# A change to a kernel

A Trainium2 kernel in Tile for eight cores. Each change is traced through the code before it is run; then its result is given, and at the end why.

## The inputs

From the reference program:

~~~python
kernel_name = 'mk_adj_preln_d2_adj_r2_e70964'
_drawn_inputs = setup_float32
def setup_float32(seed: int=0):
    np.random.seed(seed)
    _w = jnp.asarray
    def _rec_inputs():
        import jax
        import jax.numpy as jnp
        _gk = jax.random.key(0)
        x = -0.0005207 + 1.001 * jax.random.normal(jax.random.fold_in(_gk, 1), (4096, 128), jnp.float32)
        _a = jax.random.bernoulli(jax.random.fold_in(_gk, 2), 0.00195312, (4096, 4096))
        _a = jnp.logical_or(_a, jnp.swapaxes(_a, -1, -2))
        _a = jnp.logical_or(_a, jnp.eye(4096, dtype=bool))
        _af = _a.astype(jnp.float32)
        _af = _af * jax.random.uniform(jax.random.fold_in(_gk, 3), (4096, 4096), jnp.float32, 0.05, 2.05)
        adj = _af
        return (x, adj)
    x, adj = _rec_inputs()
    def _L0_gnn_setup():
        import jax, jax.numpy as jnp
        import numpy as np
        N = 4096
        D = 128
        CUTOFF = 1.0
        MU = 1.0
        SIGMA = 0.5
        def sensitivity(r, mu, sigma):
            return jnp.exp(-(1.0 / r - 1.0 / mu) ** 2 / (2.0 * sigma * sigma))
        key = jax.random.key(0)
        k_z, k_d, k_w = jax.random.split(key, 3)
        z = jax.random.normal(k_z, (N, D), dtype=jnp.float32)
        dist_matrix = jax.random.uniform(k_d, (N, N), dtype=jnp.float32) * 2.0 + 0.05
        W = jax.random.normal(k_w, (D, D), dtype=jnp.float32)
        B = jnp.zeros((D,), dtype=jnp.float32)
        return {'z': z, 'dist_matrix': dist_matrix, 'W': W, 'B': B}
    _L0_gnn_all = _L0_gnn_setup()
    _L0_gnn_in = {k: v for k, v in _L0_gnn_all.items() if k in ('W', 'B')}
    del _L0_gnn_all
    def _L1_gnn_setup():
        import jax, jax.numpy as jnp
        import numpy as np
        N = 4096
        D_IN = 128
        D_OUT = 128
        key = jax.random.key(0)
        k1, k2, k3 = jax.random.split(key, 3)
        x = jax.random.normal(k1, (N, D_IN), dtype=jnp.float32)
        adj = jax.random.uniform(k2, (N, N), dtype=jnp.float32)
        W = jax.random.normal(k3, (D_OUT, D_IN), dtype=jnp.float32) * (1.0 / np.sqrt(D_IN))
        return {'x': x, 'adj': adj, 'W': W}
    _L1_gnn_all = _L1_gnn_setup()
    _L1_gnn_in = {k: v for k, v in _L1_gnn_all.items() if k in ('W',)}
    del _L1_gnn_all
    return {'x': x, 'adj': adj, 'L0_gnn_W': _L0_gnn_in['W'], 'L0_gnn_B': _L0_gnn_in['B'], 'L1_gnn_W': _L1_gnn_in['W']}
def setup_float32(seed=0):
    import zlib
    import numpy as np
    out = dict(_drawn_inputs(seed))
    spreads = {'L0_gnn_B': (0.0, 0.435)}
    factors = {}
    for name, (base, spread) in spreads.items():
        noise = np.random.default_rng([zlib.crc32(name.encode()), seed]).standard_normal(out[name].shape)
        drawn = base * np.exp(spread * noise) if base else spread * noise
        out[name] = jnp.asarray(drawn.astype(out[name].dtype))
    for name, factor in factors.items():
        out[name] = (out[name] * factor).astype(out[name].dtype)
    return out
def setup_inputs():
    return {k: jnp.asarray(v).astype(jnp.bfloat16) for k, v in setup_float32(0).items()}
~~~

## The kernel

This version passes the check below.

~~~python
import math
from contextlib import ExitStack
import concourse.bass as bass
from concourse import mybir
from concourse.libnrt import get_dma_mask_from_physical, logical_to_physical_core_id
BF = mybir.dt.bfloat16
F16 = mybir.dt.float16
F32 = mybir.dt.float32
I16 = mybir.dt.int16
U16 = mybir.dt.uint16
AF = mybir.ActivationFunctionType
OP = mybir.AluOpType
ET = mybir.EngineType
ALL = [list(range(8))]
CH = 4
NCH = 8
W = CH * 512
EPS = 1e-5
GSCALE = math.sqrt(math.pi) / 2.0
ONE = 0x3F80
LOW = 0x3E00
PIECES = ((0, 1), (2, 3))
EARLY = (1, 1, 1)
PAIRS = (0, 1)
ORDER = """
    heat:T heat:T d0:V heat:T heat:T a0:V heat:T stats:V heat:T p0:G heat:T d1:V deg1:T rs:A a1:V
    heat:T ln0:A hn:V heat:T p1:G deg2:T ex0:A d2:V a2:V deg0:T hT:A ia01:G p2:V ln1:A hm:T d3:V
    deg3:T ia00:V ex1:A a3:V heat:T q2:G sq0:A d4:V deg4:T ia11_0:G ia10_0:V a4:V heat:T heat:T p3:V
    ln2:A p4:G eg0:A d5:V deg5:T a5:V heat:T q3:V heat:T p5:G q4:V ex2:A d6:V deg6:T msg:A a6:V
    ln3:A heat:T ln4:A heat:T p6:V q5:G ex3:A deg7:T d7:V ex4:A q6:V ip3_0:G ln5:A a7:V heat:T ln6:A
    heat:T p7:V rdy:G ex5:A heat:T heat:T ex6:A q7:V heat:T ip2_0:V ln7:A ip6_1:G ia31_0:V arrive:D
    heat:T dsb:V ex7:A heat:T ia30_0:V ip6_0:G dct:T ia20_0:V ia11_1:V ia21_0:V g1_0:A ia61_0:G
    ia60_0:V ip5_1:V ip4_0:V ip7_0:V g23_0:A ip4_1:G m1_0:T ia40_0:V ia71_0:V m0:T ia70_0:V ia41_0:G
    ip5_0:V ia10_1:V g67_0:A ip2_1:V m23_0:T ia50_0:G ia51_0:V ip3_1:V ia41_1:V heat:T ia61_1:V
    ia21_1:G dcc:V g45_0:A ip7_1:V m67_0:T ia20_1:V diag:G ia60_1:V ia31_1:V heat:T ia51_1:V
    ia30_1:V ia71_1:G g1_1:A m45_0:T ia50_1:V xT:V g23_1:A dinv:G heat:T xa:V ia70_1:V xm:T heat:T
    ia40_1:G xb:V heat:T g67_1:A vm:T m1_1:T xt:V xp:G m23_1:T xz:V g45_1:A m67_1:T o:T m45_1:T
"""
def input_shard_spec():
    rows = ("core_a", "core_b", "hbm")
    return {"x": (rows, None), "adj": (rows, None)}
def kernel(tc, ins, outs):
    nc = tc.nc
    x, adj, w0, b0, w1 = (ins[k] for k in ("x", "adj", "L0_gnn_W", "L0_gnn_B", "L1_gnn_W"))
    out = outs[0]
    V, S, G, T = nc.vector, nc.scalar, nc.gpsimd, nc.tensor
    with (
        tc.sbuf_pool(name="sb", bufs=1) as sb,
        tc.sbuf_pool(name="wk", bufs=2) as wk,
        tc.psum_pool(name="pa", bufs=1) as pa,
        tc.psum_pool(name="pm", bufs=2) as pm,
        tc.psum_pool(name="pl", bufs=1) as pl,
        tc.manual_schedule(engines={ET.Activation, ET.DVE, ET.PE, ET.Pool, ET.SP}),
        ExitStack() as stack,
    ):
        msg_all = sb.tile([128, 8, 4, 128], BF, name="msg_all")
        z_all = [sb.tile([128, 8, 128], BF, name=f"z_all{b}") for b in range(4)]
        o_all = [sb.tile([128, 8, len(g), 128], BF, name=f"o_all{q}") for q, g in enumerate(PIECES)]
        shared = [msg_all[:]] + [z[:] for z in z_all] + [o[:] for o in o_all]
        xn = sb.tile([128, 4, 128], BF, name="xn")
        at_all = sb.tile([128, NCH * W + 512], BF, name="at_all")
        at = [at_all[:, c * W:(c + 1) * W].rearrange("p (k i) -> p k i", k=CH) for c in range(NCH)]
        w0s = sb.tile([128, 128], BF, name="w0s")
        w1s = sb.tile([128, 128], BF, name="w1s")
        b0s = sb.tile([1, 128], BF, name="b0s")
        S.dma_start(out=xn[:], in_=x[:, :].rearrange("(b p) d -> p b d", p=128))
        S.preload_act_table_set("natural_log_exp_and_others")
        flips = []
        for c in range(NCH):
            flips.append(nc.sync.dma_start_transpose(out=at[c], in_=adj[:, c * 512:(c + 1) * 512]))
            if c == 4:
                nc.sync.dma_start(out=w0s[:], in_=w0[:, :])
                nc.sync.dma_start(out=b0s[:], in_=b0[:].rearrange("(o d) -> o d", o=1))
        nc.sync.dma_start(out=w1s[:], in_=w1[:, :])
        pid = G.partition_id()
        ident = sb.tile([128, 128], BF, name="ident")
        G.memset(ident[:], 1.0)
        G.affine_select(out=ident[:], in_=ident[:], compare_op=OP.is_equal, fill=0.0, base=0, pattern=[[-1, 128]], channel_multiplier=1)
        ident32 = sb.tile([128, 128], F32, name="ident32")
        G.tensor_copy(ident32[:], ident[:])
        cmat = sb.tile([128, 128], BF, name="cmat")
        V.memset(cmat[:], 0.0)
        ones = sb.tile([128, 128], BF, name="ones")
        V.memset(ones[:], 1.0)
        mean_bf = sb.tile([128, 1], BF, name="mean_bf")
        V.memset(mean_bf[:], 1.0 / 128)
        mean_f = sb.tile([128, 1], F32, name="mean_f")
        V.memset(mean_f[:], 1.0 / 128)
        bias = sb.tile([128, 4], F32, name="bias")
        V.memset(bias[:, 0:1], -math.sqrt(2.0))
        V.memset(bias[:, 1:2], -1.0)
        V.memset(bias[:, 2:3], -math.log(GSCALE))
        V.memset(bias[:, 3:4], -2.0 - math.log(GSCALE))
        half = sb.tile([128, 4], F32, name="half")
        V.memset(half[:], -0.5)
        st = sb.tile([128, 4, 6], F32, name="st")
        mv = sb.tile([128, 4, 2], F32, name="mv")
        rs = sb.tile([128, 4], F32, name="rs")
        hn = sb.tile([128, 4, 128], BF, name="hn")
        hT = sb.tile([128, 4, 128], BF, name="hT")
        msg = sb.tile([128, 4, 128], BF, name="msg")
        xT = sb.tile([128, 512], BF, name="xT")
        w1T = sb.tile([128, 128], BF, name="w1T")
        dsb = sb.tile([128, 512], F32, name="dsb")
        dc = sb.tile([128, 8], F32, name="dc")
        dinv = sb.tile([128, 4], F32, name="dinv")
        deg_ps = pa.tile([128, 512], F32, name="deg_ps", tag="deg")
        agg_ps = [pa.tile([128, 256], F32, name=f"agg_ps{h}", tag=f"agg{h}") for h in range(2)]
        p1s, p2s, lns, vs, ips = ({} for _ in range(5))
        aa = sb.tile([128, NCH, CH, 512], BF, name="aa")
        hps, mps, dcp = [], [], []
        link = {}
        heat = pl.tile([128, 512], F32, name="heat", tag="l2")
        def warm(n):
            for _ in range(n):
                T.matmul(heat[:], lhsT=ident[:], rhs=ident[:, None, :].broadcast_to([128, 4, 128]), start=True, stop=True)
        def evac(E, out, in_, relu=False):
            if E is S:
                S.activation(out=out, in_=in_, func=AF.Relu) if relu else S.copy(out, in_)
            elif relu:
                V.tensor_scalar(out=out, in0=in_, scalar1=0.0, scalar2=None, op0=OP.max)
            else:
                V.tensor_copy(out, in_)
        def exchange(dst, src, k, how):
            cc, sems = link["cc"], link["sems"]
            cc.remote_dma_broadcast_einops(dst[:], src, remote_sem=sems[k], repeat=how)
            cc.wait_inc(sems[k], 16, acquire=[dst[:]])
        warm(8)
        xps = []
        def t_stats(E):
            xps.append(pl.tile([128, 4, 128], BF, name="xps", tag="l0"))
            for b in range(4):
                T.transpose(xps[0][:, b, :], xn[:, b, :], ident[:])
            warm(2)
            for b in range(4):
                V.bn_stats(out=st[:, b, :], in_=xn[:, b, :])
            for b in range(4):
                V.bn_aggr(out=mv[:, b, :], in_=st[:, b, :])
            V.tensor_scalar(out=rs[:], in0=mv[:, :, 1], scalar1=EPS, scalar2=None, op0=OP.add)
        def t_rs(E):
            S.activation(out=rs[:], in_=rs[:], func=AF.Ln)
            S.activation(out=rs[:], in_=rs[:], func=AF.Exp, scale=-0.5)
        def t_hn(E):
            for b in range(4):
                V.tensor_scalar(out=hn[:, b, :], in0=xn[:, b, :], scalar1=mv[:, b, 0:1], scalar2=rs[:, b:b + 1], op0=OP.subtract, op1=OP.mult)
            V.tensor_scalar(out=cmat[:], in0=ident[:], scalar1=-1.0 / 128, scalar2=None, op0=OP.add)
            hps.append(pm.tile([128, 4, 128], BF, name="hps", tag="m"))
            for b in range(4):
                T.transpose(hps[0][:, b, :], hn[:, b, :], ident[:])
        def t_hT(E):
            evac(E, hT[:], hps[0][:], relu=True)
        def t_msg(E):
            evac(E, msg[:], mps[0][:])
        def t_xT(E):
            evac(E, xT[:], xps[0][:].rearrange("p b d -> p (b d)"))
        def t_rdy(E):
            cc = link["cc"] = stack.enter_context(tc.collective(replica_groups=ALL, shared_outs=shared, sems=9))
            link["sems"] = cc.sems
            for sig in cc.barrier_signals:
                for f in flips:
                    tc.add_manual_dep(sig, f.ins.name, mybir.DependencyInfo(mybir.DependencyClass.Sync, mybir.DependencyReason.DATA), reason="transposes first")
            exchange(msg_all, msg[:], 0, "R p b d -> S p R b d")
        def own(b):
            return slice(256 * (b // 2) + b % 2, 256 * (b // 2) + 256, 2)
        wpp = []
        def t_dsb(E):
            V.tensor_scalar(out=dsb[:], in0=deg_ps[:], scalar1=1.0, scalar2=None, op0=OP.add)
        def t_dct(E):
            wpp.append(pl.tile([128, 128], BF, name="wps", tag="l1"))
            T.transpose(wpp[0][:], w1s[:], ident[:])
            dcp.append(pm.tile([128, 8], F32, name="dc_ps", tag="m"))
            dc_ps = dcp[0]
            for b in range(4):
                T.matmul(dc_ps[:, b:b + 1], lhsT=dsb[:, b * 128:(b + 1) * 128], rhs=mean_f[:], start=True, stop=True)
            for b in range(4):
                T.matmul(dc_ps[:, 4 + b:5 + b], lhsT=dsb[:, own(b)], rhs=mean_f[:], start=True, stop=True)
        def t_dcc(E):
            V.tensor_copy(w1T[:], wpp[0][:])
            V.tensor_copy(dc[:], dcp[0][:])
        def t_hm(E):
            mps.append(pm.tile([128, 4, 128], F32, name="mps", tag="m"))
            for b in range(4):
                T.matmul(mps[0][:, b, :], lhsT=hT[:, b, :], rhs=w0s[:], start=True, stop=False)
                T.matmul(mps[0][:, b, :], lhsT=ones[0:1, :], rhs=b0s[:], start=False, stop=True)
        def t_d(E, c):
            d = aa[:, c]
            if E is S:
                S.activation(out=d.bitcast(I16), in_=at[c].bitcast(I16), func=AF.Copy, bias=-float(ONE))
            else:
                V.tensor_scalar(out=d.bitcast(I16), in0=at[c].bitcast(I16), scalar1=-ONE, scalar2=None, op0=OP.add)
        tally = []
        def t_deg(E, c):
            for k in range(CH):
                tally.append(k)
                T.matmul(deg_ps[:], lhsT=ones[:], rhs=at[c][:, k, :], start=len(tally) == 1, stop=len(tally) == CH * NCH)
        def t_a(E, c):
            a = aa[:, c]
            V.tensor_scalar(out=a.bitcast(U16), in0=a.bitcast(U16), scalar1=0x10000 + LOW - ONE, scalar2=ONE - 0x10000, op0=OP.max, op1=OP.add)
        def t_p(E, c):
            p1 = p1s[c] = wk.tile([128, 2, 512], F16, name="p1", bufs=8)
            E.tensor_tensor(out=p1[:], in0=aa[:, c, 0:2, :], in1=aa[:, c, 2:4, :], op=OP.mult)
        def t_q(E, c):
            p2 = p2s[c] = wk.tile([128, 512], F16, name="p2", bufs=8)
            E.tensor_tensor(out=p2[:], in0=p1s[c][:, 0, :], in1=p1s[c][:, 1, :], op=OP.mult)
        def t_ln(E, c):
            if c in PAIRS:
                ln = lns[c] = wk.tile([128, 2, 512], F32, name="lnp", bufs=1)
                S.activation(out=ln[:], in_=p1s[c][:], func=AF.Ln)
            else:
                ln = lns[c] = wk.tile([128, 512], F32, name="ln", bufs=2)
                S.activation(out=ln[:], in_=p2s[c][:], func=AF.Ln)
        def t_ex(E, c):
            if c in PAIRS:
                v = ips[c] = wk.tile([128, 2, 512], F16, name="ip", bufs=8)
            else:
                v = vs[c] = wk.tile([128, 512], F16, name="v", bufs=8)
            S.activation(out=v[:], in_=lns[c][:], func=AF.Exp, scale=-1.0)
        def cols(h):
            return slice(0, 512) if h is None else slice(256 * h, 256 * h + 256)
        def size(h):
            return 512 if h is None else 256
        def t_ip(E, c, h=None):
            if c not in ips:
                ips[c] = wk.tile([128, 2, 512], F16, name="ip", bufs=8)
            i = cols(h)
            E.tensor_tensor(out=ips[c][:, :, i], in0=vs[c][:, None, i].broadcast_to([128, 2, size(h)]), in1=p1s[c][:, :, i], op=OP.mult)
        def t_ia(E, c, t, h=None):
            i = cols(h)
            a = aa[:, c, (t if c in PAIRS else 1 - t)::2, i]
            E.tensor_tensor(out=a.bitcast(F16), in0=ips[c][:, t, None, i].broadcast_to([128, 2, size(h)]), in1=a, op=OP.mult)
        def t_g(E, cs, h=None):
            g = aa[:, cs[0]:cs[-1] + 1:max(1, cs[-1] - cs[0]), :, cols(h)]
            S.activation(out=g, in_=g.bitcast(F16), func=AF.Derivative_Erf, scale=math.sqrt(2.0), bias=bias[:, 0:1])
        def t_sq(E, c):
            u = aa[:, c].bitcast(F16)
            if E is S:
                S.activation(out=u, in_=u, func=AF.Square, bias=bias[:, 1:2])
            else:
                V.tensor_scalar(out=u, in0=u, scalar1=-1.0, scalar2=None, op0=OP.add)
                V.tensor_tensor(out=u, in0=u, in1=u, op=OP.mult)
        def t_eg(E, c):
            S.activation(out=aa[:, c], in_=aa[:, c].bitcast(F16), func=AF.Exp, scale=-2.0, bias=bias[:, 2:3])
        count = [0, 0]
        def gather(cs, h):
            for e in (0, 1) if h is None else (h,):
                for c in cs:
                    for k in range(CH):
                        count[e] += 1
                        T.matmul(agg_ps[e][:], lhsT=msg_all[:, c, (k + 2) % CH, :], rhs=aa[:, c, k, cols(e)], start=count[e] == 1, stop=count[e] == CH * NCH)
        x1b = sb.tile([128, 512], BF, name="x1b")
        xcb = sb.tile([128, 256], BF, name="xcb")
        sq1 = sb.tile([128, 512], BF, name="sq1")
        h1 = sb.tile([128, 512], BF, name="h1")
        tt = [sb.tile([128, 2], F32, name=f"t{q}") for q in range(2)]
        ss = [sb.tile([128, 2], F32, name=f"s{q}") for q in range(2)]
        z = [sb.tile([128, 128], BF, name=f"z{b}") for b in range(4)]
        xc = {}
        def chain_a(q):
            i = cols(q)
            V.scalar_tensor_tensor(out=x1b[:, i], in0=agg_ps[q][:], scalar=GSCALE, in1=xT[:, i], op0=OP.mult, op1=OP.add)
        def chain_m(q):
            i = cols(q)
            for j in range(1 + q):
                xc[q, j] = pm.tile([128, 256], F32, name=f"xc{q}{j}", tag="m")
                T.matmul(xc[q, j][:], lhsT=cmat[:], rhs=x1b[:, i], start=True, stop=True)
        def chain_b(q):
            i = cols(q)
            if q == 0:
                V.tensor_copy(xcb[:], xc[0, 0][:])
                V.tensor_tensor(out=sq1[:, i], in0=xcb[:], in1=xcb[:], op=OP.mult)
                V.tensor_scalar(out=h1[:, i], in0=xcb[:], scalar1=0.0, scalar2=None, op0=OP.max)
            else:
                S.activation(out=sq1[:, i], in_=xc[1, 0][:], func=AF.Square)
                V.tensor_scalar(out=h1[:, i], in0=xc[1, 1][:], scalar1=0.0, scalar2=None, op0=OP.max)
        zps, vps = {}, {}
        def chain_v(q, between=lambda: None):
            var_ps = vps[q] = pm.tile([128, 2], F32, name=f"var{q}", tag="m")
            z_ps = zps[q] = pm.tile([128, 2, 128], F32, name=f"zp{q}", tag="m")
            for b in range(2):
                T.matmul(var_ps[:, b:b + 1], lhsT=sq1[:, 256 * q + 128 * b:256 * q + 128 * b + 128], rhs=mean_bf[:], start=True, stop=True)
            between()
            for b in range(2):
                T.matmul(z_ps[:, b, :], lhsT=h1[:, 256 * q + 128 * b:256 * q + 128 * b + 128], rhs=w1T[:], start=True, stop=True)
        def chain_c(q):
            V.scalar_tensor_tensor(out=tt[q][:], in0=vps[q][:], scalar=EPS, in1=dc[:, 2 * q:2 * q + 2], op0=OP.add, op1=OP.mult)
        def chain_d(q):
            if q == 0:
                G.tensor_tensor(out=ss[q][:], in0=tt[q][:], in1=half[:, 0:2], op=OP.pow)
            else:
                S.activation(out=tt[q][:], in_=tt[q][:], func=AF.Ln)
                S.activation(out=ss[q][:], in_=tt[q][:], func=AF.Exp, scale=-0.5)
        def chain_e(q):
            for j in range(2):
                b = 2 * q + j
                V.tensor_scalar(out=z[b][:], in0=zps[q][:, j, :], scalar1=ss[q][:, j:j + 1], scalar2=None, op0=OP.mult)
                exchange(z_all[b], z[b][:], 1 + b, "R p d -> S p R d")
        x1n = []
        def residual(q):
            if q == 0:
                x1n.append(pa.tile([128, 4, 128], BF, name="x1n", tag="deg"))
            for b in (2 * q, 2 * q + 1):
                T.transpose(x1n[0][:, b, :], x1b[:, own(b)], ident[:])
        def t_diag(E):
            diag = at_all[:, bass.ds(pid * W, W + 512)].rearrange("p (k i) -> p k i", k=CH)[:, :, 0:128]
            G.tensor_tensor(out=diag, in0=diag, in1=ident[:, None, :].broadcast_to([128, CH, 128]), op=OP.add)
        def t_dinv(E):
            G.tensor_tensor(out=dinv[:], in0=dc[:, 4:8], in1=half[:], op=OP.pow)
        o_ps = []
        blocks = [(k, b) for k in (0, 1) for b in range(4)] + [(k, b) for g in ((0, 1), (2, 3)) for k in (2, 3) for b in g]
        def spread(n):
            if not o_ps:
                o_ps.extend(pl.tile([128, 128], F32, name=f"o_ps{b}", tag=f"l{b}") for b in range(3))
                o_ps.append(pa.tile([128, 128], F32, name="o_ps3", tag="agg0"))
            for _ in range(n):
                k, b = blocks.pop(0)
                for c in range(8):
                    T.matmul(o_ps[b][:], lhsT=at[c][:, k, own(b)], rhs=z_all[k][:, c, :], start=(k == 0 and c == 0), stop=(k == 3 and c == 7))
        plain = {
            "stats": t_stats, "rs": t_rs, "hn": t_hn, "hT": t_hT, "msg": t_msg, "xT": t_xT, "rdy": t_rdy,
            "dsb": t_dsb, "dcc": t_dcc, "diag": t_diag, "dinv": t_dinv,
            "dct": t_dct, "hm": t_hm, "arrive": lambda E: None,
            "xm": lambda E: chain_m(0), "vm": lambda E: chain_v(0), "xa": lambda E: chain_a(0), "xb": lambda E: chain_b(0), "xt": lambda E: chain_c(0),
            "xp": lambda E: chain_d(0), "xz": lambda E: (chain_e(0), residual(0)),
        }
        chunked = {"d": t_d, "deg": t_deg, "a": t_a, "p": t_p, "q": t_q, "ln": t_ln, "ex": t_ex, "sq": t_sq, "eg": t_eg}
        for word in ORDER.split():
            name, eng = word.split(":")
            E = {"V": V, "A": S, "G": G, "T": T, "D": None}[eng]
            body, _, tail = name.partition("_")
            kind = body.rstrip("0123456789")
            num = [int(ch) for ch in body[len(kind):]]
            h = int(tail) if tail else None
            if kind == "heat":
                warm(1)
            elif kind == "o":
                spread(1)
            elif kind == "m":
                gather(num, h)
            elif kind in plain:
                plain[kind](E)
            elif kind == "ia":
                t_ia(E, *num, h)
            elif kind == "ip":
                t_ip(E, *num, h)
            elif kind == "g":
                t_g(E, num, h)
            else:
                chunked[kind](E, *num)
        S.preload_act_table_set("natural_log_exp_and_others")
        chain_a(1)
        spread(EARLY[0])
        chain_m(1)
        chain_b(1)
        spread(EARLY[1])
        chain_v(1, lambda: spread(EARLY[2]))
        chain_c(1)
        chain_d(1)
        chain_e(1)
        spread(len(blocks) - 8)
        residual(1)
        spread(8)
        where = {b: (q, j) for q, g in enumerate(PIECES) for j, b in enumerate(g)}
        for b in range(4):
            rl = wk.tile([128, 128], F32, name="rl")
            S.activation(out=rl[:], in_=o_ps[b][:], func=AF.Relu, scale=dinv[:, b:b + 1])
            q, j = where[b]
            V.tensor_tensor(out=o_all[q][:, 0, j], in0=rl[:], in1=x1n[0][:, b, :], op=OP.add)
        orow = out[:, :].rearrange("(r g p b) d -> g p r b d", r=8, g=2, b=2)
        cc, sems = link["cc"], link["sems"]
        for arm in tc.SwitchCoreId([ET.Pool, ET.SP], n=256):
            base = arm.logical - arm.logical % 8
            phys = [logical_to_physical_core_id(base + r, arm.node_id_4) for r in range(8)]
            me = arm.logical % 8
            for k in range(4) if me else ():
                q, j = where[k]
                slot = 5 + 2 * q + me // 4
                cc.remote_dma(
                    o_all[q][:, me, j],
                    o_all[q][:, 0, j],
                    remote_sem=sems[slot],
                    pid=phys[0] % 8,
                    routing_id=arm.pa.rid,
                    dma_engine_mask=get_dma_mask_from_physical(phys[me], phys[0]),
                )
            if me == 0:
                count = [get_dma_mask_from_physical(p, phys[0]).bit_count() for p in phys]
                for q in range(2):
                    for k, ranks in enumerate((slice(0, 4), slice(4, 8))):
                        cc.wait_inc(sems[5 + 2 * q + k], 2 * sum(count[max(1, 4 * k):4 * k + 4]), acquire=[o_all[q][:, ranks]])
                        nc.sync.dma_start(out=orow[q][:, ranks], in_=o_all[q][:, ranks])
~~~

## The check

Each version is built for the chip and then run in the instruction-level simulator with its race detector on. The run must end, and the outputs must be finite and agree with the reference within bounds. A version can fail by a data race, a semaphore race, a deadlock, NaN or inf, wrong values, a read of memory that it has not written, or a refusal by the build. The simulator fills memory that was never written with NaN and refuses most reads of bytes that still belong to an earlier tile. Tile gives a tile its slot at its first write; tiles of one tag take their slots in the order in which the code first writes them, while other ready work may be reordered; a deadlock over slots is found when the kernel is built. The race detector takes semaphore waits and drains, with what follows from them, as order. Queue order serves between TensorE's matmuls and transposes, except in the row-tile case below; on another engine it does not order a compute instruction's write after an earlier compute instruction's read, whatever the distance. It also counts as data races, when nothing orders them, two engines on one PSUM bank and 32-partition quadrant, reads included; two matmuls from different row tiles of one tiling mode into one bank and quadrant; and two Pool instructions in which different Q7 cores both read or both write the same 16 partitions, the cores being counted from each operand's start partition. A wait on an engine's compute instruction covers its earlier compute instructions. Most reads of SBUF or PSUM bytes last written under another tensor's name are refused, padding included.

## Change 1, to the kernel above

~~~diff
--- before.py
+++ after.py
@@ -23,18 +23,18 @@
 EARLY = (1, 1, 1)
 PAIRS = (0, 1)
 ORDER = """
-    heat:T heat:T d0:V heat:T heat:T a0:V heat:T stats:V heat:T p0:G heat:T d1:V deg1:T rs:A a1:V
-    heat:T ln0:A hn:V heat:T p1:G deg2:T ex0:A d2:V a2:V deg0:T hT:A ia01:G p2:V ln1:A hm:T d3:V
-    deg3:T ia00:V ex1:A a3:V heat:T q2:G sq0:A d4:V deg4:T ia11_0:G ia10_0:V a4:V heat:T heat:T p3:V
-    ln2:A p4:G eg0:A d5:V deg5:T a5:V heat:T q3:V heat:T p5:G q4:V ex2:A d6:V deg6:T msg:A a6:V
-    ln3:A heat:T ln4:A heat:T p6:V q5:G ex3:A deg7:T d7:V ex4:A q6:V ip3_0:G ln5:A a7:V heat:T ln6:A
-    heat:T p7:V rdy:G ex5:A heat:T heat:T ex6:A q7:V heat:T ip2_0:V ln7:A ip6_1:G ia31_0:V arrive:D
-    heat:T dsb:V ex7:A heat:T ia30_0:V ip6_0:G dct:T ia20_0:V ia11_1:V ia21_0:V g1_0:A ia61_0:G
-    ia60_0:V ip5_1:V ip4_0:V ip7_0:V g23_0:A ip4_1:G m1_0:T ia40_0:V ia71_0:V m0:T ia70_0:V ia41_0:G
-    ip5_0:V ia10_1:V g67_0:A ip2_1:V m23_0:T ia50_0:G ia51_0:V ip3_1:V ia41_1:V heat:T ia61_1:V
-    ia21_1:G dcc:V g45_0:A ip7_1:V m67_0:T ia20_1:V diag:G ia60_1:V ia31_1:V heat:T ia51_1:V
-    ia30_1:V ia71_1:G g1_1:A m45_0:T ia50_1:V xT:V g23_1:A dinv:G heat:T xa:V ia70_1:V xm:T heat:T
-    ia40_1:G xb:V heat:T g67_1:A vm:T m1_1:T xt:V xp:G m23_1:T xz:V g45_1:A m67_1:T o:T m45_1:T
+    heat:T heat:T d0:V heat:T heat:T a0:V heat:T stats:V heat:T p0:G heat:T heat:T d1:V rs:A a1:V
+    ln0:A hn:V p1:G deg2:T ex0:A d2:V a2:V heat:T hT:A heat:T ia01:G ia00:V ln1:A hm:T d3:V deg3:T
+    p2:V ex1:A a3:V heat:T q2:G sq0:A deg4:T d4:V p3:G a4:V deg0:T ia10_0:V ln2:A p4:V heat:T eg0:A
+    d5:V heat:T ia11_1:G heat:T a5:V heat:T q4:V heat:T p5:G q3:V ln4:A deg6:T d6:V ln3:A a6:V ex2:A
+    deg5:T msg:A p6:V q5:G ex4:A deg1:T d7:V ex3:A q6:V rdy:G ln5:A deg7:T a7:V ln6:A p7:V ex5:A
+    ip3_0:G heat:T arrive:D ex6:A heat:T q7:V ip4_0:V heat:T ln7:A ip5_0:G ip2_0:V heat:T ia41_0:V
+    ex7:A heat:T ia21_0:V ia20_0:V ia30_0:G ia31_0:V m0:T ip6_0:V ia51_0:V ia40_0:G g23_0:A dsb:V
+    heat:T ip7_1:V dct:T ia11_0:G ia50_0:V ip7_0:V ip6_1:V g45_0:A ia70_0:V ip2_1:G ia61_0:V
+    ia71_0:V m23_0:T ia60_0:V ia71_1:G ip4_1:V ia20_1:V g67_0:A m45_0:T ip5_1:V ia61_1:V ia50_1:G
+    ia10_1:V heat:T ip3_1:V ia31_1:V ia60_1:G g1_0:A m67_0:T ia70_1:V xT:V g1_1:A diag:G ia21_1:V
+    m1_0:T ia30_1:V heat:T ia41_1:V g23_1:A xa:V ia51_1:G xm:T heat:T xb:V heat:T dcc:V vm:T g67_1:A
+    xt:V ia40_1:V m23_1:T xp:G dinv:G xz:V m1_1:T g45_1:A m67_1:T o:T m45_1:T
 """
 def input_shard_spec():
     rows = ("core_a", "core_b", "hbm")
@@ -384,7 +384,9 @@
                 )
             if me == 0:
                 count = [get_dma_mask_from_physical(p, phys[0]).bit_count() for p in phys]
-                for q in range(2):
-                    for k, ranks in enumerate((slice(0, 4), slice(4, 8))):
+                for q, parts in enumerate(((slice(0, 4), slice(4, 8)), (slice(1, 4), slice(4, 8)))):
+                    if q == 1:
+                        nc.sync.dma_start(out=orow[1][:, 0:1], in_=o_all[1][:, 0:1])
+                    for k, ranks in enumerate(parts):
                         cc.wait_inc(sems[5 + 2 * q + k], 2 * sum(count[max(1, 4 * k):4 * k + 4]), acquire=[o_all[q][:, ranks]])
                         nc.sync.dma_start(out=orow[q][:, ranks], in_=o_all[q][:, ranks])
~~~

### Trace

1. The diff, hunk by hunk.
   - `ORDER`: the whole issue order is rewritten. It touches every tile in `aa`, `p1`, `p2`, `ln`, `v`, `ip`, the PSUM tags `m`, `l0`, `l1`, `l2`, `deg`, `agg0`, and the engine of some words (`p3` V to G, `p4` G to V). Shapes, pools and `bufs` stay. Some halves change engine or place, for example `ia11_1:G` early and `ia41_0:V`.
   - Final stores: for `q == 1`, rank 0 is stored by its own DMA before any wait, and the first ranged wait and store covers ranks 1 to 3 instead of 0 to 3. It touches `o_all[1]`, `orow[1]` and `sems[7]`, `sems[8]`.

2. Is every word still present, with its operands ready? The deg words run 2, 3, 4, 0, 6, 5, 1, 7. That is eight times `CH` = 32 matmuls, so `tally` reaches `CH * NCH` and `dsb:V` comes after `deg7:T`. The gathers run `m0`, `m23_0`, `m45_0`, `m67_0`, `m1_0` for half 0 and `m0`, `m23_1`, `m1_1`, `m67_1`, `m45_1` for half 1. Each gives 8 chunks by 4 = 32 matmuls, and the start and stop flags fall on the first and last. `xa:V` follows `m1_0:T`, so half 0 is complete.

3. Does each `g` follow its `ia` words?
   - `g23_0` follows `ia20_0`, `ia21_0`, `ia30_0`, `ia31_0`.
   - `g45_0` follows `ia41_0`, `ia51_0`, `ia40_0`, `ia50_0`.
   - `g67_0` follows `ia70_0`, `ia61_0`, `ia71_0`, `ia60_0`.
   - `g1_0` follows `ia10_0` and `ia11_0`; `g1_1` follows `ia11_1` and `ia10_1`.
   - `g23_1` follows `ia20_1`, `ia31_1`, `ia21_1`, `ia30_1`.
   - `g67_1` follows `ia71_1`, `ia61_1`, `ia60_1`, `ia70_1`.
   - `g45_1` follows `ia50_1`, `ia41_1`, `ia51_1`, `ia40_1`.

   No half is scaled after its activation.

4. Does each `ia` follow its `ip`? `ip4_0` precedes `ia41_0`, `ip5_0` precedes `ia51_0`, `ip7_1` precedes `ia71_1`, `ip2_1` precedes `ia20_1`, `ip3_1` precedes `ia31_1`. Each `ip` follows its `ex`: `ex3:A` before `ip3_0:G`, `ex6:A` before `ip6_0:V`, `ex7:A` before `ip7_1:V`. For `PAIRS`, `ex0` precedes `ia01`, and `ex1` precedes `ia10_0`.

5. New engine operands. `p3:G` multiplies `aa` halves into a `p1` tile, all SBUF. The Trainium skill's PSUM page says GpSimd cannot touch PSUM; no Pool word here names a PSUM tile. Both operands start at partition 0, so each Q7 core keeps its own 16 partitions.

6. PSUM tag `m`, `bufs=2`. First writes: `hps` (`hn`), `mps` (`hm`), `dc_ps` (`dct`), `xc00` (`xm`), `var0` and `zp0` (`vm`), then the tail. `dc_ps` takes the slot that `hT:A` freed, and `xc00` the slot that `msg:A` freed. `var0` takes the slot of `xc00`, which `xb:V` frees before `vm:T`. `zp0` needs `dc_ps` freed by `dcc:V`, which is now late but still before `vm:T`. The words `dcc:V`, then `xt:V`, then `dinv:G` also keep the writes of `dc` ahead of its reads. This tag closes.

7. Tags `l0`, `l1`, `deg`: `xT:V` releases `xps` before `o:T`, `dcc:V` releases `wps`, and `dsb:V` releases `deg_ps` before `residual(0)` in `xz`. The tags `p1`, `p2`, `v` and `ip` have `bufs=8`, with at most eight tiles each. These close on the counts.

8. Tag `lnp`, `bufs=1`: the words on A are `ln0`, `ex0`, `ln1`, `ex1`. Each tile is read by its `ex` before the next is written. Closed.

9. Tag `ln`, `bufs=2`: `ln = lns[c] = wk.tile([128, 2 ...` is for pairs only; chunks 2 to 7 use `wk.tile([128, 512], F32, name="ln", bufs=2)`. The only reader is `S.activation(out=v[:], in_=lns[c][:], func=AF.Exp, scale=-1.0)` in `t_ex`.
   In the old order the words on A are `ln2`, `ex2`, `ln3`, `ln4`, `ex3`, `ex4`, `ln5`, `ln6`, `ex5`, `ex6`, `ln7`, `ex7`, so at most two are live at once.
   In the new order they are `ln2:A`, `eg0:A`, `ln4:A`, `ln3:A`, `ex2:A`, `msg:A`, `ex4:A`, `ex3:A`. `ln2` takes slot 0 and `ln4` slot 1. `ln3` is the third first write of the tag and needs a free slot.

10. Can slot 0 be free at `ln3`? It is released when `ex2` has read it, and `ex2:A` stands after `ln3:A` on the same engine. Slot 1 is released by `ex4:A`, later still. So `ln3` waits for `ex2`, and `ex2` stands behind `ln3` in ScalarE's queue, which the Trainium skill's PSUM page calls strict FIFO.

11. Could the scheduler lift `ex2` above `ln3`? `ex2` has its data and its own `v` slot, so a free scheduler could take it. The kernel opens `tc.manual_schedule(engines={ET.Activation, ...})`, which names Activation among the engines whose order is the code's. The body of that call is not printed. Its name, its engine set and a hand-placed `ORDER` with an engine on each word leave the written order as the reading that fits. Under it the cycle is closed without any timing.

12. The rest of the tag: `ex2`, `ex4`, `ex3`, `ln5`, `ln6`, `ex5`, `ex6`, `ln7`, `ex7` would hold at most two. Only the place of `ex2` after `ln3` breaks the count.

13. Final stores. Rank 0 of `o_all[1]` is written by core 0's own `V.tensor_tensor(out=o_all[q][:, 0, j], ...)` for j = 0 and 1, so the unwaited DMA reads local bytes that Tile tracks. No sender targets slot 0, because the senders use `me` from 1 to 7. The wait for `slice(1, 4)` has k = 0, so its sum is `count[1:4]` on `sems[7]`; k = 1 gives `count[4:8]` on `sems[8]`, as before. The stores cover ranks 0, 1 to 3 and 4 to 7 with no gap. This hunk closes.

14. `rdy:G` now stands earlier but after `msg:A`, and its barrier signals still get a dependency on every transpose in `flips`. `diag:G` stands after all `d` and `deg` words, the readers of the undisturbed `at`. Both close.

15. Weighing: the store change and the dependencies of the new order hold. The third `ln` tile is requested while both slots await `Exp` reads that sit behind it on ScalarE, on every timing. The forecast is a slot deadlock, found when the kernel is built. The one doubt is whether the builder may move `ex2` up despite the manual schedule.

Verdict before the run: it deadlocks (chance of passing: 8 in 100).

### Result

The version deadlocked.

~~~text
concourse.bass_interp.DeadlockException: Deadlock detected!
Tile ln_317 (needed by I-318, InstActivation from kernel.py::211) is waiting for a slot of tag 'ln' (without tag= or offset=, a tile's tag is its name) of pool 'wk' (bufs=2); all of that tag's slots are held by ln_291, ln_310.
If the tiles on a line above must be live at the same time, raise bufs= for their tag or give some of them another tag.
Core 0, ins I-321, InstActivation from kernel.py::217 deadlocked waiting for instruction I-318, InstActivation from kernel.py::211 to start in instruction I-321
Core 0, ins I-326, InstTensorCopy from kernel.py::119 deadlocked waiting for instruction I-321, InstActivation from kernel.py::217 to start in instruction I-326
Core 0, ins I-332, InstActivation from kernel.py::217 deadlocked waiting for instruction I-321, InstActivation from kernel.py::217 to start in instruction I-332
Core 0, ins I-332, InstActivation from kernel.py::217 deadlocked waiting for instruction I-326, InstTensorCopy from kernel.py::119 to start in instruction I-332
Core 0, ins I-339, InstActivation from kernel.py::217 deadlocked waiting for instruction I-318, InstActivation from kernel.py::211 to complete in instruction I-339
Core 0, ins I-339, InstActivation from kernel.py::217 deadlocked waiting for instruction I-332, InstActivation from kernel.py::217 to start in instruction I-339
Core 0, ins I-345, InstRemoteDMABroadcastHostgenTriggerAnt from kernel.py::126 deadlocked waiting for instruction I-326, InstTensorCopy from kernel.py::119 to complete in instruction I-345
Core 0, ins I-346, InstRemoteWaitInc from kernel.py::127 deadlocked waiting for instruction I-345, InstRemoteDMABroadcastHostgenTriggerAnt from kernel.py::126 to complete in instruction I-346
Core 0, ins I-348, InstActivation from kernel.py::211 deadlocked waiting for instruction I-339, InstActivation from kernel.py::217 to start in instruction I-348
Core 0, ins I-348, InstActivation from kernels/tile_own_a0abd4
~~~

## Trying a fix

Steps 9 and 10 found it: `ln_291` and `ln_310` are the tiles of `ln2` and `ln4`, `ln_317` that of `ln3` (I-318), and I-321 is the `ex2` queued behind it. A third buffer supplies the slot and keeps the new `ORDER`.

~~~diff
--- before.py
+++ after.py
@@ -208,5 +208,5 @@
                 S.activation(out=ln[:], in_=p1s[c][:], func=AF.Ln)
             else:
-                ln = lns[c] = wk.tile([128, 512], F32, name="ln", bufs=2)
+                ln = lns[c] = wk.tile([128, 512], F32, name="ln", bufs=3)
                 S.activation(out=ln[:], in_=p2s[c][:], func=AF.Ln)
         def t_ex(E, c):
~~~

The live count peaks at three, `ln2`, `ln4` and `ln3`, then never exceeds two, so three slots close the tag. The extra slot costs 2 KiB per partition; the printed tiles come to roughly 165 KiB of about 208 KiB. Every other word stands after its producers and slot releases in `ORDER`. What remains is a fault that the build stopped short of, such as one in the early `rdy:G` or the split store, which seems unlikely. Chance of passing: 88 in 100.

The patched version passed the check.

The run confirms that three `ln` slots suffice for the build and the check, with the whole change kept; the patched version was not run on a chip. The patch cures the fault and adds no order. It gives up 2 KiB of SBUF per partition. The new `ORDER` and the split final store passed together, so neither is proven alone. No other tag in the code shows the same slip.

## Why change 1 failed

The deciding rule comes from the message and the code: a tile takes one of its tag's `bufs` slots at its first write, and a manual order closes a cycle when every tile that holds a slot has a reader queued behind the writer that needs one.

Before the change `ex2:A` preceded `ln3:A`, so at most two tiles of the tag were live. `lnp` stays safe at one buffer, since `ln0`, `ex0`, `ln1`, `ex1` alternate.

On a chip. The build stops while the instructions are being ordered, so no program exists and nothing reaches a chip.

The trace in hindsight. The forecast was right, and steps 9 and 10 decided it. Step 12 is false in "Only the place of `ex2` after `ln3` breaks the count": `ex4:A` also stands after `ln3:A`, and either one moved ahead of `ln3` would free a slot.

Step 11 guessed at `tc.manual_schedule`, whose body is not printed. The message settles that doubt: the later `Exp` waits for the `Ln` to start, so the written order held. The split final store in step 13 stands unchanged in the patched version, which passed.

To carry over. When a manual order of tile writers and readers is rewritten, walk it and count live tiles per tag against `bufs`. A first write that exceeds the count deadlocks when every tile that holds a slot still has a read that must come after that write, in the same engine's order or through waits on other engines.
